# A change to a kernel

A Trainium2 kernel in raw Bass for eight cores. Each change is traced through the code before it is run; then its result is given, and at the end why.

## The inputs

From the reference program:

~~~python
kernel_name = 'mk_macaron_d1_jaxref_1024_81f2fd'
~~~

The reference program's inputs, by name, type and shape, before any split over the cores:

~~~text
L0_attn_hidden_states: float32 [8, 2048, 1024]
L0_attn_Wq: float32 [1024, 1024]
L0_attn_Wk: float32 [1024, 1024]
L0_attn_Wv: float32 [1024, 1024]
L0_attn_Wg1: float32 [128, 1024]
L0_attn_Wg2: float32 [1024, 128]
L0_attn_g_norm_weight: float32 [1024]
L0_attn_Wo: float32 [1024, 1024]
L0_ffn_q_w: float32 [1024, 1024]
L0_ffn_k_w: float32 [1024, 1024]
L0_ffn_v_w: float32 [64, 1024, 128]
L0_ffn_o_w: float32 [64, 128, 1024]
L0_ffn_sel_v_w: float32 [64, 1024]
L0_ffn_sel_o_w: float32 [64, 1024]
L0_ffn_route_scale: float32 [1]
~~~

## The kernel

This version passes the check below. Parts that the changes do not touch are left out, as marked.

~~~python
import contextlib
import numpy as np
import concourse.bass as bass
import concourse.mybir as mybir
from concourse.bass_utils import run_bass_kernel_spmd
F32 = mybir.dt.float32
BF16 = mybir.dt.bfloat16
AF = mybir.ActivationFunctionType
ALU = mybir.AluOpType
AX = mybir.AxisListType
T = 2048
D = 1024
H = 8
E = 8
NT = 16
ND = 8
NCH = 16
EPS_LN = 1e-5
EPS_GLA = 1e-5
SCALE_FFN = float(1.0 / np.sqrt(128.0))
SCALE_GLA = float(128.0 ** -0.5)
NEG_BIG = -1.0e30
class Signal:
    def __init__(self, handle, step):
        self.handle = handle
        self.step = step
        self.n = 0
    def on(self, instruction):
        instruction.then_inc(self.handle, self.step)
        self.n += 1
        return self.n
class Engine:
    def __init__(self, engine):
        self.e = engine
        self.past = {}
    def wait_ge(self, signal, count):
        if count > self.past.get(id(signal), 0):
            self.past[id(signal)] = count
            self.e.wait_ge(signal.handle, count * signal.step)
    def wait_bank(self, freed, bank):
        if bank in freed:
            self.wait_ge(*freed[bank])
COMPUTE_SIGNALS = (
    "cast",
    "ln_var", "ln_veps", "ln_lg", "ln_rstd", "ln_half", "ln_nmr", "ln_xst", "ln_tp", "ln_xn",
    "sel_ps", "sel_ev", "sig", "g_m1", "g_eq1", "g_mk", "g_m2", "g_f", "g_ge", "g_gp",
    "vgate", "ogate",
# ... lines 48 to 55 left out
DMA_SIGNALS = ("ident_in", "const_in", "stg0", "stg1", "gsc0", "gsc1", "gbc", "y_out")
class Pieces:
    def __init__(self):
        self.all = []
        self.groups = {}
    def add(self, name, pieces):
        first = len(self.all)
        for source, dest in pieces:
            self.all.append((source, dest))
        self.groups[name] = (first, len(self.all))
    def last(self, name):
        return self.groups[name][1]
def head_slices(din_t, dst, dst0, h):
    out = []
    for g in range(2):
        v = din_t.ap().rearrange("p (c j) -> p c j", c=ND)
        out.append((v[:, g * 4:(g + 1) * 4, h * 128:(h + 1) * 128],
                    dst[:, dst0 + g * 512:dst0 + (g + 1) * 512].rearrange("p (c j) -> p c j", c=4)))
    return out
def columns(din_t, col0, ncols, dst, dst0):
    return [(din_t.ap()[:, col0 + i * 512:col0 + (i + 1) * 512],
             dst[:, dst0 + i * 512:dst0 + (i + 1) * 512]) for i in range(ncols // 512)]
NSL = H * 4
SPLIT = NSL - 4
def prologue_groups(g):
    return [("sel", g), ("k", 0, g), ("q", 0, g)]
def lead_groups():
    return [("v", 0, i, eg) for i in range(2) for eg in range(2)]
# ... lines 84 to 123 left out
def final_groups():
    for j in range(5, 8):
        yield ("o", NSL - 2, j)
    yield ("den", NSL - 1)
    yield ("ctx", NSL - 1)
    for j in range(8):
        yield ("o", NSL - 1, j)
def bank_numbers():
    banks = {}
    for group in ([g for k in range(4) for g in prologue_groups(k)] + lead_groups()
                  + [g for n in range(NSL) for _, g in slot_groups(n)]
                  + list(final_groups())):
        if group[0] not in ("ctx", "gate"):
            banks[group] = len(banks) % 4
    return banks
NU = 16
def build_program():
    nc = bass.Bass("TRN2", target_bir_lowering=False)
    din = {}
    def inp(name, shape, dtype=F32):
        din[name] = nc.dram_tensor(name, list(shape), dtype, kind="ExternalInput")
# ... lines 145 to 153 left out
    gsc = nc.dram_tensor("gsc", [2 * 4 * 64, 512], BF16)
    y = nc.dram_tensor("y", [128, NT * D], F32, kind="ExternalOutput")
    stk = contextlib.ExitStack()
    def sb(name, part, free, dt):
        return stk.enter_context(nc.sbuf_tensor(name, [part, free], dt))
    def psr(name, part, free, dt):
        return stk.enter_context(nc.psum_tensor(name, [part, free], dt))
    with stk:
        X = sb("X", 128, NT * D, F32)
        XN = sb("XN", 128, ND * T, BF16)
        ARN = sb("ARN", 128, 16384, BF16)
        WA = sb("WA", 128, 8192, BF16)
        WB = sb("WB", 128, 8192, BF16)
        QKW = sb("QKW", 128, 2048, BF16)
        STG = sb("STG", 128, 1024, F32)
        QH = sb("QH", 128, T, BF16)
        KH = sb("KH", 128, T, BF16)
        VH = sb("VH", 128, T, BF16)
        U1 = sb("U1", 128, T, F32)
        EXPT = sb("EXPT", 128, 1024, BF16)
        CTXH = sb("CTXH", 128, 1024, BF16)
        GTM = sb("GTM", 128, NT * 64, F32)
        GOTM = sb("GOTM", 128, NT * 64, BF16)
        GFMH = sb("GFMH", 128, 1024, BF16)
        SCR = sb("SCR", 128, 512, F32)
        SC2 = sb("SC2", 128, 512, F32)
        LNS = sb("LNS", 128, 64, F32)
        IDT = sb("IDT", 128, 128, BF16)
        TRIU = sb("TRIU", 128, 128, BF16)
        ONESB = sb("ONESB", 128, 128, BF16)
        ONESF = sb("ONESF", 128, 128, F32)
        VACC = sb("VACC", 128, 256, F32)
        CTXN = sb("CTXN", 128, 512, BF16)
        ROUTE = sb("ROUTE", 128, 1, F32)
        GNW = sb("GNW", 128, ND, F32)
        PSP = psr("psp", 128, 2048, F32)
        PSB = [PSP[:, i * 512:(i + 1) * 512] for i in range(4)] + [
            psr("psb4", 128, 512, F32)[:, :], psr("psb5", 128, 512, F32)[:, :]]
        PBB = [psr(f"pbb{i}", 128, 1024, BF16) for i in range(2)]
# ... lines 193 to 195 left out
        S.x_in = [Signal(stk.enter_context(nc.semaphore(f"x_in{i}")), 16) for i in range(NT)]
        (S.cast, S.ln_var, S.ln_veps, S.ln_lg, S.ln_rstd, S.ln_half, S.ln_nmr, S.ln_xst, S.ln_tp,
# ... lines 198 to 206 left out
         S.wo_ps, S.wo_add) = (
            Signal(stk.enter_context(nc.semaphore(n)), 1) for n in COMPUTE_SIGNALS)
        S.ident_in, S.const_in, S.stg0, S.stg1, S.gsc0, S.gsc1, S.gbc, S.y_out = (
            Signal(stk.enter_context(nc.semaphore(n)), 16) for n in DMA_SIGNALS)
        S.stg = (S.stg0, S.stg1)
        S.gsc = (S.gsc0, S.gsc1)
        def gla_weights(idx):
            hp, kind = idx // 3, idx % 3
            slot = (idx % 4) * 2048
            if kind < 2:
                src = din[("wk_t", "wq_t")[kind]]
                return (head_slices(src, WA, slot, 2 * hp) + head_slices(src, WA, slot + 1024, 2 * hp + 1))
            src = din["wv_t"].ap().rearrange("p (c j) -> p c j", c=ND)
            return [(src[:, 2 * g:2 * g + 2, hp * 256:(hp + 1) * 256],
                     WA[:, slot + g * 512:slot + (g + 1) * 512].rearrange("p (c j) -> p c j", c=2))
                    for g in range(4)]
        def big_buffer(f, item):
            return (WA[:, :], WB[:, :], ARN[:, 8192:16384])[(item + f) % 3]
        def value_weights(f, h):
            return big_buffer(f, 2 * h - 2 if h else -1)
        def output_weights(f, h):
            return ARN[:, 8192:16384] if (f, h) == (0, 7) else big_buffer(f, 2 * h + 1)
        def value_pieces(f, h):
            return [p for dc in range(ND)
                    for p in columns(din["fv"], dc * H * D + h * 1024, 1024, value_weights(f, h), dc * 1024)]
        def output_pieces(f, h):
            return columns(din["fo"], h * 8192, 8192, output_weights(f, h), 0)
        def head_pieces(h):
            return head_slices(din["fq_t"], QKW, 0, h) + head_slices(din["fk_t"], QKW, 1024, h)
        def slot_loads(f, n):
# ... lines 237 to 248 left out
            elif q4 < 3:
                if h + 2 < H:
                    out.append((("fv0", "fv1")[q4 - 1], f, h + 2))
                elif f == 0 and h + 1 == H:
                    out += [("gw", 2 * q4 - 2), ("gw", 2 * q4 - 1)]
            elif h + 1 < H:
# ... lines 255 to 258 left out
        FSEL = GFMH
# ... lines 260 to 272 left out
            contents["gw", idx] = gla_weights(idx)
        early = ((("fsel", 0), ("qk", 0, 0), ("fv0", 0, 0), ("fv1", 0, 0)),
                 (("fv0", 1, 0), ("fv1", 1, 0), ("qk", 1, 0), ("fsel", 1)))
        P = Pieces()
        for f in range(2):
            for name in early[f]:
                P.add(name, contents[name])
            for n in range(NSL):
                for name in slot_loads(f, n):
                    P.add(name, contents[name])
            if f == 0:
                P.add("wo1", contents["wo1"])
                for idx in range(4, 12):
                    P.add(("gw", idx), contents["gw", idx])
        BANK = bank_numbers()
        def FH(f, h):
            return f * H + h
        def FHQ(f, h, q4):
            return (f * H + h) * 4 + q4
        def GW(hp, kind):
            return ((hp * 3 + kind) % 4) * 2048
        def QS(u, z):
            return QH[:, (u % 2) * 1024 + z * 512:(u % 2) * 1024 + (z + 1) * 512]
        def EK(u, z):
            return (EXPT, CTXH)[u % 2][:, z * 512:(z + 1) * 512]
        def VS(u, i):
            return VH[:, (u % 2) * 1024 + i * 256:(u % 2) * 1024 + (i + 1) * 256]
        def KF(z):
            return U1[:, z * 512:(z + 1) * 512]
        def ZF(z):
            return U1[:, 1024 + z * 512:1024 + (z + 1) * 512]
        def CARRY(z):
            return LNS[:, z:z + 1]
        GNWS = LNS[:, 8:16]
        SSQ = LNS[:, 16:32]
        INV = LNS[:, 32:48]
        GB = (SCR, SC2)
        GTB = GTM[:, :].bitcast(BF16)
        def PTM(z):
            return GTB[:, z * 512:(z + 1) * 512]
        KTT = GTB[:, 1024:2048]
        def SQ(z):
            return GOTM[:, z * 512:(z + 1) * 512]
        def SPB(c):
            return GFMH[:, (c % 2) * 256:(c % 2 + 1) * 256]
        BA = PSB[0:2]
        BSC = PSB[2:4]
        BO = PSB[4:6]
        BKT = PBB[0]
        BST = PBB[1][:, :].bitcast(F32)
        def ES(r):
            return (EXPT[:, 0:512], EXPT[:, 512:1024], CTXH[:, 0:512], CTXH[:, 512:1024])[r % 4]
        UB = U1[:, :].bitcast(BF16)
        LNT = (VH[:, 0:1024], VH[:, 1024:2048], EXPT, CTXH)
        GSCR = ARN[:, 0:4096].bitcast(F32)
        GCTX = ARN[:, 0:4096]
        GBC = ARN[:, 4096:8192]
        RDEN = GOTM[:, :].bitcast(F32)
        DEN = (SCR, SC2)
        BS = PSB[4:6]
        BCTX = (PBB[0][:, :].bitcast(F32), PBB[1][:, :].bitcast(F32))
        def KHB(h):
            return KH[:, :] if h % 2 == 0 else UB[:, 2048:4096]
        def VHB(h):
            return VH[:, :] if h % 2 == 0 else UB[:, 0:2048]
        def QK0(f, wi, g):
            return f * 8 + 2 * g + 1 - wi
        def QKN(f, h, wi, g):
            return (f * (H - 1) + h - 1) * 8 + (1 - wi) * 4 + g
        def SL(f, n):
            return f * NSL + n
        def UZ(u, z):
            return u * 2 + z
        def den_count(f, n, t2):
            done = f * (SPLIT * 15 + (NSL - SPLIT) * 7)
            if n < SPLIT:
                return done + n * 15 + t2
            return done + SPLIT * 15 + (n - SPLIT) * 7 + t2 // 2
        def odd_count(f, n, t2):
            return (f * (NSL - SPLIT) + n - SPLIT) * 8 + (t2 - 1) // 2
        def ODD(n):
            return KH[:, (n % 2) * 1024:(n % 2 + 1) * 1024].bitcast(F32)
        def wait_summed(engine, f, n, t2):
            if n < 0:
                engine.wait_ge(S.den, den_count(f - 1, NSL, 0))
            elif n < SPLIT or t2 % 2 == 0:
                engine.wait_ge(S.den, den_count(f, n, max(1 + n // SPLIT, t2)))
            else:
                engine.wait_ge(S.odd, odd_count(f, n, max(3, t2)))
        def sp_program(e):
            sp = Engine(e)
            def load_x(i):
                S.x_in[i].on(sp.e.dma_start(X[:, i * D:(i + 1) * D], din["x"].ap()[:, i * D:(i + 1) * D]))
# ... lines 366 to 373 left out
        def pool_program(e):
            gp = Engine(e)
            def cast_piece(p):
                gp.wait_ge(S.stg[p % 2], p // 2 + 1)
                S.cast.on(gp.e.tensor_copy(P.all[p][1], STG[:, (p % 2) * 512:(p % 2 + 1) * 512]))
            def cast(name):
                for p in range(*P.groups[name]):
                    cast_piece(p)
            def wait_free(name):
                kind = name[0] if isinstance(name, tuple) else name
                if kind == "fv0":
# ... lines 385 to 389 left out
                    else:
                        gp.wait_ge(S.o_ps, FHQ(name[1], h - 1, 3) * 8 + 8)
                elif kind == "fo0" and name[2] == 0:
                    gp.wait_ge(S.wo_ps, 32 * name[1])
                elif kind == "fo0":
# ... lines 395 to 418 left out
            for f in range(2):
                if f == 1:
                    gp.wait_ge(S.vp_ps, NU * 2)
                    cast(("fv0", 1, 0))
                    cast(("fv1", 1, 0))
                    gp.wait_ge(S.gp_ps, NU * 2)
                    cast(("qk", 1, 0))
                    gp.wait_ge(S.oc_ps, NU * 2)
                    gp.wait_ge(S.spb, NU * 4)
                    cast(("fsel", 1))
                else:
# ... lines 430 to 449 left out
        def pe_program(e):
            pe = Engine(e)
            freed = {}
            def mm(out, lhsT, rhs, start, stop):
                return pe.e.matmul(out, lhsT, rhs, start=start, stop=stop, skip_group_check=True)
            def norm_tile(ln, i):
                pe.wait_ge(S.ident_in, 1)
                pe.wait_ge(S.ln_xst, ln * NT + i + 1)
                pe.wait_bank(freed, ("t", i % 2))
                for dc in range(ND):
                    last = pe.e.transpose(PBB[i % 2][:, dc * 128:(dc + 1) * 128],
                                          LNT[i % 4][:, dc * 128:(dc + 1) * 128],
                                          IDT[:, :])
                S.ln_tp.on(last)
                freed[("t", i % 2)] = (S.ln_xn, ln * NT + i + 1)
            def select_gates(f, g):
                b = BANK["sel", g]
# ... lines 467 to 518 left out
            def output_group(f, n, j):
                b = BANK["o", n, j]
                tl, dh = j // 2, j % 2
                w = output_weights(f, n // 4)
                pe.wait_ge(S.gctx, SL(f, n) * 4 + tl + 1)
                pe.wait_ge(S.cast, P.last(("fo1", f, n // 4)))
                pe.wait_bank(freed, b)
                for x in range(E):
                    last = mm(PSB[b], GCTX[:, x * 512 + tl * 128:x * 512 + (tl + 1) * 128],
                              w[:, x * 1024 + dh * 512:x * 1024 + (dh + 1) * 512], x == 0, x == E - 1)
                S.o_ps.on(last)
                freed[b] = (S.o_ev, SL(f, n) * 8 + j + 1)
            def group(f, g):
                if g[0] == "sel":
                    select_gates(f, g[1])
                elif g[0] in ("q", "k"):
                    head_group(f, "qk".index(g[0]), g[1], g[2])
                elif g[0] == "v":
                    expert_group(f, g[1], g[2], g[3])
                elif g[0] == "gt":
                    gate_transposes(f, g[1])
                elif g[0] == "den":
                    denominators(f, g[1])
                elif g[0] == "o":
                    output_group(f, g[1], g[2])
            def scores(f, r):
                n, t2 = r // NT, r % NT
                h, q4 = n // 4, n % 4
                if h == 0:
                    pe.wait_ge(S.qk0_ev, QK0(f, 1, t2 // 4) + 1)
                    pe.wait_ge(S.qk0_ev, QK0(f, 0, q4) + 1)
                else:
                    pe.wait_ge(S.qk_ev, QKN(f, h, 1, t2 // 4) + 1)
                    pe.wait_ge(S.qk_ev, QKN(f, h, 0, q4) + 1)
                pe.wait_bank(freed, 4 + r % 2)
                S.s_ps.on(mm(BS[r % 2], KHB(h)[:, t2 * 128:(t2 + 1) * 128],
                             QH[:, q4 * 512:(q4 + 1) * 512], True, True))
                freed[4 + r % 2] = (S.es, f * NSL * NT + r + 1)
            def context(f, r):
                n, t2 = r // NT, r % NT
                h = n // 4
                pe.wait_ge(S.es, f * NSL * NT + r + 1)
                pe.wait_ge(S.vh, FH(f, h) * NT + t2 + 1)
                if t2 == 0:
                    pe.wait_bank(freed, ("t", n % 2))
                last = mm(BCTX[n % 2], VHB(h)[:, t2 * 128:(t2 + 1) * 128], ES(r), t2 == 0, t2 == NT - 1)
                if t2 == NT - 1:
                    S.ctx_ps.on(last)
                    freed[("t", n % 2)] = (S.cs, SL(f, n) + 1)
            def ffn(f):
                for i in range(NT):
                    norm_tile(2 * f, i)
                    if i >= 4 and i % 4 < 3:
                        group(f, prologue_groups(i // 4 - 1)[i % 4])
                for g in prologue_groups(3) + lead_groups():
                    group(f, g)
                scores(f, 0)
                scores(f, 1)
                for n in range(NSL):
                    placed = slot_groups(n)
                    for t2 in range(NT):
                        r = n * NT + t2
                        if r + 2 < NSL * NT:
                            scores(f, r + 2)
                        for at, g in placed:
                            if at == t2:
                                group(f, g)
                        context(f, r)
                for g in final_groups():
                    group(f, g)
            def key_group(u, z):
                hp, q4 = u // 4, u % 4
                pe.wait_ge(S.cast, P.last(("gw", hp * 3)))
                pe.wait_bank(freed, z)
                w0 = GW(hp, 0) + z * 1024
                for dc in range(ND):
                    last = mm(BA[z], WA[:, w0 + dc * 128:w0 + (dc + 1) * 128],
                              XN[:, dc * T + q4 * 512:dc * T + (q4 + 1) * 512], dc == 0, dc == ND - 1)
                S.kp_ps.on(last)
                freed[z] = (S.ke, UZ(u, z) + 1)
            def query_group(u, z):
                hp, q4 = u // 4, u % 4
                pe.wait_ge(S.cast, P.last(("gw", hp * 3 + 1)))
                pe.wait_bank(freed, z)
                w0 = GW(hp, 1) + z * 1024
                for dc in range(ND):
                    last = mm(BA[z], WA[:, w0 + dc * 128:w0 + (dc + 1) * 128],
                              XN[:, dc * T + q4 * 512:dc * T + (q4 + 1) * 512], dc == 0, dc == ND - 1)
                S.qp_ps.on(last)
                freed[z] = (S.pq_ev, UZ(u, z) + 1)
            def value_group(u, g):
                hp, q4 = u // 4, u % 4
                pe.wait_ge(S.cast, P.last(("gw", hp * 3 + 2)))
                pe.wait_bank(freed, 2 + g)
                w0 = GW(hp, 2)
                for tl in range(2):
                    t0 = q4 * 512 + (2 * g + tl) * 128
                    for dc in range(ND):
                        last = mm(BSC[g][:, tl * 256:(tl + 1) * 256], XN[:, dc * T + t0:dc * T + t0 + 128],
                                  WA[:, w0 + dc * 256:w0 + (dc + 1) * 256], dc == 0, dc == ND - 1)
                S.vp_ps.on(last)
                freed[2 + g] = (S.vev, UZ(u, g) + 1)
            def gate_group(u, z):
                hp, q4 = u // 4, u % 4
                h = 2 * hp + z
                pe.wait_ge(S.cast, P.last("wg2"))
                pe.wait_ge(S.g1_ev, q4 + 1)
                pe.wait_bank(freed, z)
                S.gp_ps.on(mm(BA[z], QKW[:, 1024 + h * 128:1024 + (h + 1) * 128],
                              G1[:, q4 * 512:(q4 + 1) * 512], True, True))
                freed[z] = (S.gb, UZ(u, z) + 1)
# ... lines 630 to 646 left out
            def chunk(u, j):
                first = u % 4 == 0 and j == 0
                c = slice(j * 128, (j + 1) * 128)
                for z in range(2):
# ... lines 651 to 657 left out
                        pe.wait_ge(S.spb, u * 4 + j)
                        last = mm(BO[z][:, c], SPB(u * 4 + j - 1)[:, zc], QS(u, z)[:, c], False, True)
                    if j == 3:
                        S.oc_ps.on(last)
                        freed[4 + z] = (S.sqb, UZ(u, z) + 1)
                pe.wait_ge(S.ktt, u + 1)
                if first:
                    pe.wait_bank(freed, ("t", 1))
                for z in range(2):
                    zc = slice(z * 128, (z + 1) * 128)
                    last = mm(BST[:, zc], KTT[:, (z * 4 + j) * 128:(z * 4 + j + 1) * 128],
                              VS(u, j)[:, zc], first and z == 0, True)
                S.st_ps.on(last)
                freed[("t", 1)] = (S.spb, u * 4 + j + 1)
            def squares(u):
                pe.wait_bank(freed, 2)
                for j in range(4):
                    for z in range(2):
                        pe.wait_ge(S.sqb, UZ(u, z) + 1)
                        last = mm(BSC[0][:, j:j + 1], SQ(z)[:, j * 128:(j + 1) * 128], ONESB[:, 0:1],
                                  j == 0 and z == 0, True)
                S.sq_ps.on(last)
                freed[2] = (S.ssq, u + 1)
            def output_job(i, dh):
                n = i * 2 + dh
                pe.wait_ge(S.og, UZ(12 + i // 4, 1) + 1)
                pe.wait_ge(S.cast, P.last("wo1"))
                pe.wait_bank(freed, n % 4)
                for hh in range(H):
                    last = mm(PSB[n % 4], ARN[:, hh * T + i * 128:hh * T + (i + 1) * 128],
                              WB[:, hh * 1024 + dh * 512:hh * 1024 + (dh + 1) * 512], hh == 0, hh == H - 1)
                S.wo_ps.on(last)
                freed[n % 4] = (S.wo_add, n + 1)
            def gla():
                pe.wait_ge(S.cast, P.last("wg1"))
                for i in range(6):
                    norm_tile(1, i)
                for g in range(4):
                    for i in range(4 * g + 6, min(4 * g + 10, NT)):
                        norm_tile(1, i)
                    pe.wait_ge(S.ln_xn, NT + 4 * g + 4)
                    pe.wait_bank(freed, g % 2)
                    for dc in range(ND):
                        last = mm(BA[g % 2], QKW[:, dc * 128:(dc + 1) * 128],
                                  XN[:, dc * T + g * 512:dc * T + (g + 1) * 512], dc == 0, dc == ND - 1)
                    S.g1_ps.on(last)
                    freed[g % 2] = (S.g1_ev, g + 1)
                for z in range(2):
                    key_group(0, z)
                for z in range(2):
                    query_group(0, z)
                for g in range(2):
                    value_group(0, g)
                for u in range(NU):
                    more = u + 1 < NU
                    for z in range(2):
                        gate_group(u, z)
                    chunk_scores(u)
                    if more:
                        key_group(u + 1, 0)
                    chunk(u, 0)
                    if more:
                        key_group(u + 1, 1)
                    chunk(u, 1)
                    if u > 0:
                        squares(u - 1)
                    if more:
                        query_group(u + 1, 0)
                    chunk(u, 2)
                    if more:
                        query_group(u + 1, 1)
                    chunk(u, 3)
                    if more:
                        for g in range(2):
                            value_group(u + 1, g)
                for i in range(NT):
                    if i == 4:
                        squares(NU - 1)
                    for dh in range(2):
                        output_job(i, dh)
            ffn(0)
            gla()
            ffn(1)
        def act_program(e):
            act = Engine(e)
            def normalize_tile(ln, i):
                act.wait_ge(S.ln_nmr, ln * 4 + i // 4 + 1)
                act.wait_ge(S.ln_tp, ln * NT + (i - 3 if i > 3 else 0))
                S.ln_xst.on(act.e.activation(LNT[i % 4][:, :], X[:, i * D:(i + 1) * D],
                                             AF.Identity, bias=LNS[:, 32 + i:33 + i],
                                             scale=LNS[:, 48 + i:49 + i]))
            def deviation(ln, g):
                i0 = 4 * g
                rstd = LNS[:, 48 + i0:52 + i0]
                act.wait_ge(S.ln_veps, ln * 4 + g + 1)
                S.ln_lg.on(act.e.activation(rstd, rstd, AF.Ln))
                act.wait_ge(S.ln_lg, ln * 4 + g + 1)
                S.ln_rstd.on(act.e.activation(rstd, rstd, AF.Exp, scale=-0.5))
                act.wait_ge(S.ln_rstd, ln * 4 + g + 1)
            def evict_group(f, g):
                act.wait_ge(S.sel_ps, f * 4 + g + 1)
                S.sel_ev.on(act.e.copy(
                    U1[:, :].rearrange("p (s x) -> p s x", s=2)[:, :, g * 256:(g + 1) * 256].rearrange(
                        "p s (t c) -> p t s c", t=4),
                    PSB[BANK["sel", g]].rearrange("p (t s c) -> p t s c", t=4, s=2)))
                for wi in (1, 0):
                    act.wait_ge(S.qk_ps, f * H * 8 + 2 * g + 2 - wi)
                    S.qk0_ev.on(act.e.copy((QH, KH)[wi][:, g * 512:(g + 1) * 512],
                                           PSB[BANK["qk"[wi], 0, g]]))
            def sigmoid(f, k):
                act.wait_ge(S.sel_ev, f * 4 + 2 * k + 2)
                logits = U1[:, :].rearrange("p (s x) -> p s x", s=2)[:, :, k * 512:(k + 1) * 512]
                S.sig.on(act.e.activation(logits, logits, AF.Sigmoid))
            def reciprocal_denominators(f, n):
                act.wait_ge(S.dn_ps, SL(f, n) + 1)
                act.wait_ge(S.cs, SL(f, n))
                S.lden.on(act.e.activation(RDEN, PSB[BANK["den", n]], AF.Ln))
                act.wait_ge(S.lden, SL(f, n) + 1)
                S.rden.on(act.e.activation(RDEN, RDEN, AF.Exp, scale=-1.0))
            def store_gates(f, g):
                act.wait_ge(S.gt_ev, f * 4 + g + 1)
                row = (f * 4 + g) * 64
                S.gsc[g % 2].on(act.e.dma_start(gsc.ap()[row:row + 64, :],
                                                GFMH[0:64, (g % 2) * 512:(g % 2 + 1) * 512]))
            def spread_gates(f, n):
                h, q4 = n // 4, n % 4
                act.wait_ge(S.gsc[q4 % 2], f * 2 + q4 // 2 + 1)
                act.wait_ge(S.gctx, SL(f, n) * 4)
                row = (f * 4 + q4) * 64 + h * 8
                run = gsc.ap()[row:row + 8, :].rearrange("x t -> (x t)")
                S.gbc.on(act.e.dma_start(GBC, run.partition_broadcast(128)))
            def ffn(f):
                for g in range(4):
                    deviation(2 * f, g)
                    normalize_tile(2 * f, 4 * g)
                    normalize_tile(2 * f, 4 * g + 1)
                    if g > 1:
                        evict_group(f, g - 2)
                    normalize_tile(2 * f, 4 * g + 2)
                    normalize_tile(2 * f, 4 * g + 3)
                sigmoid(f, 0)
                evict_group(f, 2)
                evict_group(f, 3)
                sigmoid(f, 1)
                for n in range(NSL):
                    for t2 in range(NT):
                        r = SL(f, n) * NT + t2
                        act.wait_ge(S.s_ps, r + 1)
                        if t2 >= 4:
                            wait_summed(act, f, n, t2 - 4)
                        else:
                            wait_summed(act, f, n - 1, t2 + 12)
                        S.es.on(act.e.activation(ES(r), BS[r % 2], AF.Exp, scale=SCALE_FFN))
                        if t2 == 4 and n > 0:
                            reciprocal_denominators(f, n - 1)
                        if n == 0 and t2 in (11, 12):
                            store_gates(f, t2 - 11)
                        if n == 1 and t2 in (1, 2):
                            store_gates(f, t2 + 1)
                        if t2 == (8 if n else 13):
                            spread_gates(f, n)
                reciprocal_denominators(f, NSL - 1)
            def front(u):
                for z in range(2):
                    act.wait_ge(S.kp_ps, UZ(u, z) + 1)
                    act.wait_ge(S.kcp, UZ(u - 1, z) + 1)
                    act.wait_ge(S.ksc, UZ(u - 1, z) + 1)
                    S.ke.on(act.e.activation(KF(z), BA[z], AF.Exp))
                for z in range(2):
                    act.wait_ge(S.kcy, UZ(u, z) + 1)
                    S.klz.on(act.e.activation(ZF(z), ZF(z), AF.Ln))
                for z in range(2):
                    act.wait_ge(S.klz, UZ(u, z) + 1)
                    S.kiz.on(act.e.activation(ZF(z), ZF(z), AF.Exp, scale=-1.0))
            def inverse(q4):
                act.wait_ge(S.iv, q4 + 1)
                S.ivl.on(act.e.activation(INV[:, q4 * 4:(q4 + 1) * 4], INV[:, q4 * 4:(q4 + 1) * 4], AF.Ln))
                act.wait_ge(S.ivl, q4 + 1)
                S.inv.on(act.e.activation(INV[:, q4 * 4:(q4 + 1) * 4], INV[:, q4 * 4:(q4 + 1) * 4],
                                          AF.Exp, scale=-0.5))
            def queries(u):
                for z in range(2):
                    act.wait_ge(S.qp_ps, UZ(u, z) + 1)
                    S.pq_ev.on(act.e.activation(QS(u, z), BA[z], AF.Silu))
            def gla():
                for g in range(4):
                    deviation(1, g)
                    for i in range(4 * g, 4 * g + 4):
                        normalize_tile(1, i)
                front(0)
                queries(0)
                for u in range(NU):
                    for z in range(2):
                        act.wait_ge(S.gp_ps, UZ(u, z) + 1)
                        act.wait_ge(S.og, UZ(u - 1, z) + 1)
                        S.gb.on(act.e.activation(GB[z][:, 0:512], BA[z], AF.Silu))
                    if u + 1 < NU:
                        front(u + 1)
                    if u >= 13:
                        inverse(u - 13)
                    if u + 1 < NU:
                        queries(u + 1)
                    for z in range(2):
                        act.wait_ge(S.oc_ps, UZ(u, z) + 1)
                        act.wait_ge(S.og, UZ(u, z) + 1)
                        act.wait_ge(S.sq_ps, u)
                        S.sqb.on(act.e.activation(SQ(z), BO[z], AF.Square, scale=SCALE_GLA))
                inverse(3)
            S.ident_in.on(act.e.dma_start(IDT[:, :], din["ident"].ap()))
            for i in (0, 2, 4, 5, 6, 7, 8, 10, 12, 14):
                S.x_in[i].on(act.e.dma_start(X[:, i * D:(i + 1) * D], din["x"].ap()[:, i * D:(i + 1) * D]))
            for nm, dst in (("triu", TRIU), ("onesb", ONESB), ("onesf", ONESF),
                            ("route", ROUTE), ("gnw", GNW)):
                S.const_in.on(act.e.dma_start(dst[:, :], din[nm].ap()))
            ffn(0)
            gla()
            ffn(1)
            for i in range(NT):
                q4, tl = i // 4, i % 4
                act.wait_ge(S.o_ev, FHQ(1, H - 1, q4) * 8 + tl * 2 + 2)
                S.y_out.on(act.e.dma_start(y.ap()[:, i * D:(i + 1) * D], X[:, i * D:(i + 1) * D]))
            act.wait_ge(S.y_out, NT)
        def dve_program(e):
            dve = Engine(e)
            v = dve.e
            def statistics(ln, i):
                if ln == 0:
                    dve.wait_ge(S.x_in[i], 1)
                elif ln == 1:
                    dve.wait_ge(S.o_ev, FHQ(0, H - 1, i // 4) * 8 + (i % 4) * 2 + 2)
                else:
                    dve.wait_ge(S.wo_add, 2 * i + 2)
                st = SCR[:, (i % 2) * 12:(i % 2) * 12 + 12]
                dve.wait_ge(S.ln_var, ln * NT + i - 1)
                v.bn_stats(st[:, 0:6], X[:, i * D:i * D + 512])
                n = S.ln_half.on(v.bn_stats(st[:, 6:12], X[:, i * D + 512:(i + 1) * D]))
                dve.wait_ge(S.ln_half, n)
                S.ln_var.on(v.bn_aggr(LNS[:, 2 * i:2 * i + 2], st))
            def variance(ln, g):
                i0 = 4 * g
                mv = LNS[:, 2 * i0:2 * i0 + 8].rearrange("p (i k) -> p i k", k=2)
                rstd = LNS[:, 48 + i0:52 + i0].rearrange("p (i k) -> p i k", k=1)
                dve.wait_ge(S.ln_var, ln * NT + i0 + 4)
                S.ln_veps.on(v.tensor_scalar(rstd, mv[:, :, 1:2], EPS_LN, None, ALU.add))
            def shift(ln, g):
                i0 = 4 * g
                mv = LNS[:, 2 * i0:2 * i0 + 8].rearrange("p (i k) -> p i k", k=2)
                nmr = LNS[:, 32 + i0:36 + i0].rearrange("p (i k) -> p i k", k=1)
                rstd = LNS[:, 48 + i0:52 + i0].rearrange("p (i k) -> p i k", k=1)
                dve.wait_ge(S.ln_rstd, ln * 4 + g + 1)
                S.ln_nmr.on(v.scalar_tensor_tensor(nmr, mv[:, :, 0:1], -1.0, rstd, ALU.mult, ALU.mult))
            def place_tile(ln, i):
                dve.wait_ge(S.ln_tp, ln * NT + i + 1)
                dst = XN.ap().rearrange("p (c t) -> p c t", c=ND)[:, :, i * 128:(i + 1) * 128]
                S.ln_xn.on(v.tensor_copy(dst, PBB[i % 2].ap().rearrange("p (c q) -> p c q", c=ND)))
            def layernorm(ln):
                for i in range(4):
                    statistics(ln, i)
                variance(ln, 0)
                shift(ln, 0)
                for g in range(4):
                    for k in range(4):
                        if g < 3:
                            statistics(ln, 4 * g + 4 + k)
                        place_tile(ln, 4 * g + k)
                    if g < 3:
                        variance(ln, g + 1)
                        shift(ln, g + 1)
            def gates(f, half, k):
                done, to = ((S.vgate, GTM), (S.ogate, GOTM))[half]
                dve.wait_ge(S.sig, f * 2 + k + 1)
                if f == 0 and half == 0 and k == 0:
                    dve.wait_ge(S.const_in, 5)
                p, mk, ge = (b[:, :].rearrange("p (g e) -> p g e", e=8) for b in (
                    U1[:, half * 1024 + k * 512:half * 1024 + (k + 1) * 512], GSCR[:, 0:512], GSCR[:, 512:1024]))
                m1, m2, w = (SC2[:, j * 64:(j + 1) * 64] for j in range(3))
                m13, m23, w3 = (m.rearrange("p (g o) -> p g o", o=1) for m in (m1, m2, w))
                dve.wait_ge(S.g_m1, S.g_m1.on(v.reduce_max(m13, p, AX.X)))
                dve.wait_ge(S.g_eq1, S.g_eq1.on(
                    v.tensor_tensor(mk, p, m13.to_broadcast([128, 64, 8]), ALU.is_equal)))
                dve.wait_ge(S.g_mk, S.g_mk.on(
                    v.scalar_tensor_tensor(mk, mk, NEG_BIG, p, ALU.mult, ALU.add)))
                dve.wait_ge(S.g_m2, S.g_m2.on(v.reduce_max(m23, mk, AX.X)))
                dve.wait_ge(S.g_f, S.g_f.on(v.tensor_tensor(w, m1, m2, ALU.add)))
                dve.wait_ge(S.g_ge, S.g_ge.on(
                    v.tensor_tensor(ge, p, m23.to_broadcast([128, 64, 8]), ALU.is_ge)))
                dve.wait_ge(S.g_f, S.g_f.on(v.tensor_scalar(w, w, 1e-9, None, ALU.max)))
                n = S.g_gp.on(v.tensor_tensor(ge, ge, p, ALU.mult))
                dve.wait_ge(S.g_f, S.g_f.on(v.reciprocal(w, w)))
                dve.wait_ge(S.g_f, S.g_f.on(
                    v.tensor_tensor(w, w, ROUTE[:, 0:1].to_broadcast([128, 64]), ALU.mult)))
                dve.wait_ge(S.g_gp, n)
                done.on(v.tensor_tensor(to[:, k * 512:(k + 1) * 512].rearrange("p (g e) -> p g e", e=8), ge,
                                        w3.to_broadcast([128, 64, 8]), ALU.mult))
            def evict_gates(f, g):
                dve.wait_ge(S.gt_ps, f * 4 + g + 1)
                dve.wait_ge(S.gsc[g % 2], f * 2 + g // 2)
                S.gt_ev.on(v.tensor_copy(GFMH[0:64, (g % 2) * 512:(g % 2 + 1) * 512],
                                         PSB[BANK["gt", g]].bitcast(BF16)[0:64, 0:512]))
            def evict_head(f, wi, h, g):
                dve.wait_ge(S.qk_ps, FH(f, h) * 8 + (1 - wi) * 4 + g + 1)
                dst = QH[:, :] if wi == 0 else KHB(h)
                if wi == 0:
                    dve.wait_ge(S.s_ps, (SL(f, (h - 1) * 4 + g) + 1) * NT)
                S.qk_ev.on(v.tensor_copy(dst[:, g * 512:(g + 1) * 512], PSB[BANK["qk"[wi], h, g]]))
            def value_tile(f, h, i):
                n = (FH(f, h) * NT + i) * 8
                vacc = (VACC[:, 0:128], VACC[:, 128:256])
                dve.wait_ge(S.vh, FH(f, h) * NT + i)
                dve.wait_ge(S.vgate, f * 2 + i // 8 + 1)
# ... lines 968 to 980 left out
            def gated_context(f, n):
                m = SL(f, n)
                dve.wait_ge(S.rden, m + 1)
                dve.wait_ge(S.ctx_ps, m + 1)
                dve.wait_ge(S.gctx, m * 4)
                S.cs.on(v.tensor_tensor(CTXN[:, :], BCTX[n % 2], RDEN, ALU.mult))
                dve.wait_ge(S.cs, m + 1)
                dve.wait_ge(S.gbc, m + 1)
                dve.wait_ge(S.o_ps, m * 8)
            def gate_context(tl):
                c = slice(tl * 128, (tl + 1) * 128)
                S.gctx.on(v.tensor_tensor(
                    GCTX.rearrange("p (x t) -> p x t", x=E)[:, :, c],
                    CTXN[:, c].rearrange("p (o t) -> p o t", o=1).to_broadcast([128, E, 128]),
                    GBC.rearrange("p (x t) -> p x t", x=E)[:, :, c], ALU.mult))
            def add_odd(f, n, t2):
                r = SL(f, n) * NT + t2
                dve.wait_ge(S.es, r + 1)
                if t2 == 3:
                    dve.wait_ge(S.dn_ps, SL(f, n) - 1)
                    S.odd.on(v.tensor_tensor(ODD(n), ES(r - 2), ES(r), ALU.add))
                else:
                    dve.wait_ge(S.odd, odd_count(f, n, t2) - 1)
                    S.odd.on(v.tensor_tensor(ODD(n), ODD(n), ES(r), ALU.add))
            def join_sums(f, n):
                dve.wait_ge(S.den, den_count(f, n, 14))
                dve.wait_ge(S.odd, odd_count(f, n, 15))
                S.odd.on(v.tensor_tensor(ODD(n), ODD(n), DEN[n % 2][:, 0:512], ALU.add))
            def out_add(f, n, j):
                ti, dh = (n % 4) * 4 + j // 2, j % 2
                dve.wait_ge(S.o_ps, SL(f, n) * 8 + j + 1)
                x = X[:, ti * D + dh * 512:ti * D + (dh + 1) * 512]
                S.o_ev.on(v.scalar_tensor_tensor(x, PSB[BANK["o", n, j]], 0.5, x, ALU.mult, ALU.add))
            def group(f, g):
                if g[0] == "gate":
                    gates(f, g[1], g[2])
                elif g[0] in ("q", "k"):
                    evict_head(f, "qk".index(g[0]), g[1], g[2])
                elif g[0] == "v" and g[3] == 1:
                    value_tile(f, g[1], g[2])
                elif g[0] == "gt":
                    evict_gates(f, g[1])
                elif g[0] == "ctx":
                    gated_context(f, g[1])
                    if g[1] < SPLIT:
                        for tl in range(4):
                            gate_context(tl)
                elif g[0] == "o":
                    out_add(f, g[1], g[2])
            def ffn(f):
                layernorm(2 * f)
                gates(f, 0, 0)
                for g in lead_groups():
                    group(f, g)
                for n in range(SPLIT):
                    for _, g in slot_groups(n):
                        group(f, g)
                for n in range(SPLIT, NSL):
                    placed = slot_groups(n)
                    for t2 in range(NT):
                        for at, g in placed:
                            if at == t2:
                                group(f, g)
                        if t2 % 2 and t2 > 1:
                            add_odd(f, n, t2)
                        if n > SPLIT and 4 <= t2 < 8:
                            gate_context(t2 - 4)
                    join_sums(f, n)
                for g in final_groups():
                    group(f, g)
                    if g[0] == "ctx":
                        for tl in range(4):
                            gate_context(tl)
# ... lines 1054 to 1059 left out
                                              CARRY(z) if u % 4 else 0.0, ALU.mult, ALU.add))
                S.kcp.on(v.tensor_copy(EK(u, z), KF(z)))
                dve.wait_ge(S.ksc, UZ(u, z) + 1)
                S.kcy.on(v.tensor_copy(CARRY(z), ZF(z)[:, 511:512]))
            def normalize_query(u, z):
                dve.wait_ge(S.kiz, UZ(u, z) + 1)
                dve.wait_ge(S.pq_ev, UZ(u, z) + 1)
                S.qm.on(v.tensor_tensor(QS(u, z), QS(u, z), ZF(z), ALU.mult))
            def evict_values(u, g):
                dve.wait_ge(S.vp_ps, UZ(u, g) + 1)
                S.vev.on(v.tensor_copy(VH[:, (u % 2) * 1024 + g * 512:(u % 2) * 1024 + (g + 1) * 512], BSC[g]))
            def state_copy(u, j):
                dve.wait_ge(S.st_ps, u * 4 + j + 1)
                S.spb.on(v.tensor_copy(SPB(u * 4 + j), BST[:, 0:256]))
            def sum_squares(u):
                hp, q4 = u // 4, u % 4
                ssq = SSQ[:, q4 * 4:(q4 + 1) * 4]
                dve.wait_ge(S.sq_ps, u + 1)
                if hp == 0:
                    S.ssq.on(v.tensor_copy(ssq, BSC[0][:, 0:4]))
                else:
                    dve.wait_ge(S.ssq, u - 3)
                    S.ssq.on(v.tensor_tensor(ssq, ssq, BSC[0][:, 0:4], ALU.add))
                if hp == 3:
                    dve.wait_ge(S.ssq, u + 1)
                    S.iv.on(v.tensor_scalar(INV[:, q4 * 4:(q4 + 1) * 4], ssq, 1.0 / D, EPS_GLA,
                                            ALU.mult, ALU.add))
            def output_add(i, dh):
                n = i * 2 + dh
                dve.wait_ge(S.wo_ps, n + 1)
                dve.wait_ge(S.inv, i // 4 + 1)
                x = X[:, i * D + dh * 512:i * D + (dh + 1) * 512]
                S.wo_add.on(v.scalar_tensor_tensor(x, PSB[n % 4], INV[:, i:i + 1], x, ALU.mult, ALU.add))
            def gla():
                layernorm(1)
                dve.wait_ge(S.ln_xn, 2 * NT)
                S.gnws.on(v.tensor_scalar(GNWS, GNW[:, :], SCALE_GLA, None, ALU.mult))
                for g in range(4):
                    dve.wait_ge(S.g1_ps, g + 1)
                    S.g1_ev.on(v.tensor_copy(G1[:, g * 512:(g + 1) * 512], BA[g % 2]))
                for z in range(2):
                    scan(0, z)
                for z in range(2):
                    normalize_query(0, z)
                for g in range(2):
                    evict_values(0, g)
                for u in range(NU):
                    more = u + 1 < NU
                    dve.wait_ge(S.kt_ps, u + 1)
                    S.ktt.on(v.tensor_copy(KTT, BKT[:, :]))
                    for z in range(2):
                        dve.wait_ge(S.sc_ps, UZ(u, z) + 1)
                        S.ptm.on(v.tensor_tensor(
                            PTM(z).rearrange("p (j t) -> p j t", j=4),
                            BSC[z].rearrange("p (j t) -> p j t", j=4),
                            TRIU[:, :].rearrange("p (o t) -> p o t", o=1).to_broadcast([128, 4, 128]), ALU.mult))
                    state_copy(u, 0)
                    if more:
                        scan(u + 1, 0)
                    state_copy(u, 1)
                    if more:
                        scan(u + 1, 1)
                    if u > 0:
                        sum_squares(u - 1)
                    state_copy(u, 2)
                    state_copy(u, 3)
                    for z in range(2):
                        h = (u // 4) * 2 + z
                        o = ARN[:, h * T + (u % 4) * 512:h * T + (u % 4 + 1) * 512]
                        dve.wait_ge(S.oc_ps, UZ(u, z) + 1)
                        dve.wait_ge(S.gb, UZ(u, z) + 1)
                        dve.wait_ge(S.gnws, 1)
                        S.og.on(v.scalar_tensor_tensor(o, BO[z], GNWS[:, h:h + 1], GB[z][:, 0:512],
                                                       ALU.mult, ALU.mult))
                    if more:
                        evict_values(u + 1, 0)
                        for z in range(2):
                            normalize_query(u + 1, z)
                        evict_values(u + 1, 1)
                for i in range(NT):
                    if i == 4:
                        sum_squares(NU - 1)
                    for dh in range(2):
                        output_add(i, dh)
            ffn(0)
            gla()
            ffn(1)
        with nc.Block() as blk:
            @blk.tensor
            def _(t):
                pe_program(t)
            @blk.vector
            def _(v):
                dve_program(v)
            @blk.scalar
            def _(s):
                act_program(s)
            @blk.gpsimd
            def _(g):
                pool_program(g)
            @blk.sync
            def _(s):
                sp_program(s)
    return nc
def _prep_host(inputs):
    import ml_dtypes
    f = np.ascontiguousarray
    x = np.asarray(inputs["L0_attn_hidden_states"], dtype=np.float32)
    def fm_w(wt):
        w = np.asarray(wt, dtype=np.float32).T
        din_, dout = w.shape
        return f(w.reshape(din_ // 128, 128, dout).transpose(1, 0, 2).reshape(128, -1))
    shared = {
        "wq_t": fm_w(inputs["L0_attn_Wq"]),
        "wk_t": fm_w(inputs["L0_attn_Wk"]),
        "wv_t": fm_w(inputs["L0_attn_Wv"]),
        "wg1_t": fm_w(inputs["L0_attn_Wg1"]),
# ... lines 1177 to 1204 left out
def kernel(**inputs):
    in_maps = _prep_host(inputs)
    nc = build_program()
    res = run_bass_kernel_spmd(nc, in_maps, core_ids=list(range(8)))
    outs = []
    for r in res.results:
        yb = np.asarray(r["y"])
        outs.append(yb.reshape(128, NT, D).transpose(1, 0, 2).reshape(T, D))
    return np.stack(outs, axis=0)
~~~

## The check

Each version is built for the chip and then run in the instruction-level simulator with its race detector on. The run must end, and the outputs must be finite and agree with the reference within bounds. A version can fail by a data race, a semaphore race, a deadlock, NaN or inf, wrong values, a read of memory that it has not written, or a refusal by the build. The simulator fills memory that was never written with NaN and refuses most reads of bytes that still belong to an earlier tile. The race detector takes semaphore waits and drains, with what follows from them, as order. Queue order serves between TensorE's matmuls and transposes, except in the row-tile case below; on another engine it does not order a compute instruction's write after an earlier compute instruction's read, whatever the distance. It also counts as data races, when nothing orders them, two engines on one PSUM bank and 32-partition quadrant, reads included; two matmuls from different row tiles of one tiling mode into one bank and quadrant; and two Pool instructions in which different Q7 cores both read or both write the same 16 partitions, the cores being counted from each operand's start partition. A wait on an engine's compute instruction covers its earlier compute instructions. Most reads of SBUF or PSUM bytes last written under another tensor's name are refused, padding included.

## Change 1, to the kernel above

~~~diff
--- before.py
+++ after.py
@@ -303,6 +303,10 @@
             return U1[:, 1024 + z * 512:1024 + (z + 1) * 512]
         def CARRY(z):
             return LNS[:, z:z + 1]
+        MV = VACC[:, 0:32]
+        NMR = VACC[:, 32:48]
+        RSTD = VACC[:, 48:64]
+        STATS = (VACC[:, 64:76], VACC[:, 76:88])
         GNWS = LNS[:, 8:16]
         SSQ = LNS[:, 16:32]
         INV = LNS[:, 32:48]
@@ -567,6 +571,8 @@
                     freed[("t", n % 2)] = (S.cs, SL(f, n) + 1)
             def ffn(f):
                 for i in range(NT):
+                    if f == 1 and i < 8:
+                        output_tile(i + 8)
                     norm_tile(2 * f, i)
                     if i >= 4 and i % 4 < 3:
                         group(f, prologue_groups(i // 4 - 1)[i % 4])
@@ -688,6 +694,11 @@
                               WB[:, hh * 1024 + dh * 512:hh * 1024 + (dh + 1) * 512], hh == 0, hh == H - 1)
                 S.wo_ps.on(last)
                 freed[n % 4] = (S.wo_add, n + 1)
+            def output_tile(i):
+                if i == 4:
+                    squares(NU - 1)
+                for dh in range(2):
+                    output_job(i, dh)
             def gla():
                 pe.wait_ge(S.cast, P.last("wg1"))
                 for i in range(6):
@@ -730,11 +741,8 @@
                     if more:
                         for g in range(2):
                             value_group(u + 1, g)
-                for i in range(NT):
-                    if i == 4:
-                        squares(NU - 1)
-                    for dh in range(2):
-                        output_job(i, dh)
+                for i in range(8):
+                    output_tile(i)
             ffn(0)
             gla()
             ffn(1)
@@ -744,11 +752,10 @@
                 act.wait_ge(S.ln_nmr, ln * 4 + i // 4 + 1)
                 act.wait_ge(S.ln_tp, ln * NT + (i - 3 if i > 3 else 0))
                 S.ln_xst.on(act.e.activation(LNT[i % 4][:, :], X[:, i * D:(i + 1) * D],
-                                             AF.Identity, bias=LNS[:, 32 + i:33 + i],
-                                             scale=LNS[:, 48 + i:49 + i]))
+                                             AF.Identity, bias=NMR[:, i:i + 1],
+                                             scale=RSTD[:, i:i + 1]))
             def deviation(ln, g):
-                i0 = 4 * g
-                rstd = LNS[:, 48 + i0:52 + i0]
+                rstd = RSTD[:, 4 * g:4 * g + 4]
                 act.wait_ge(S.ln_veps, ln * 4 + g + 1)
                 S.ln_lg.on(act.e.activation(rstd, rstd, AF.Ln))
                 act.wait_ge(S.ln_lg, ln * 4 + g + 1)
@@ -887,23 +894,21 @@
                     dve.wait_ge(S.o_ev, FHQ(0, H - 1, i // 4) * 8 + (i % 4) * 2 + 2)
                 else:
                     dve.wait_ge(S.wo_add, 2 * i + 2)
-                st = SCR[:, (i % 2) * 12:(i % 2) * 12 + 12]
+                st = STATS[i % 2]
                 dve.wait_ge(S.ln_var, ln * NT + i - 1)
                 v.bn_stats(st[:, 0:6], X[:, i * D:i * D + 512])
                 n = S.ln_half.on(v.bn_stats(st[:, 6:12], X[:, i * D + 512:(i + 1) * D]))
                 dve.wait_ge(S.ln_half, n)
-                S.ln_var.on(v.bn_aggr(LNS[:, 2 * i:2 * i + 2], st))
+                S.ln_var.on(v.bn_aggr(MV[:, 2 * i:2 * i + 2], st))
             def variance(ln, g):
-                i0 = 4 * g
-                mv = LNS[:, 2 * i0:2 * i0 + 8].rearrange("p (i k) -> p i k", k=2)
-                rstd = LNS[:, 48 + i0:52 + i0].rearrange("p (i k) -> p i k", k=1)
-                dve.wait_ge(S.ln_var, ln * NT + i0 + 4)
+                mv = MV[:, 8 * g:8 * g + 8].rearrange("p (i k) -> p i k", k=2)
+                rstd = RSTD[:, 4 * g:4 * g + 4].rearrange("p (i k) -> p i k", k=1)
+                dve.wait_ge(S.ln_var, ln * NT + 4 * g + 4)
                 S.ln_veps.on(v.tensor_scalar(rstd, mv[:, :, 1:2], EPS_LN, None, ALU.add))
             def shift(ln, g):
-                i0 = 4 * g
-                mv = LNS[:, 2 * i0:2 * i0 + 8].rearrange("p (i k) -> p i k", k=2)
-                nmr = LNS[:, 32 + i0:36 + i0].rearrange("p (i k) -> p i k", k=1)
-                rstd = LNS[:, 48 + i0:52 + i0].rearrange("p (i k) -> p i k", k=1)
+                mv = MV[:, 8 * g:8 * g + 8].rearrange("p (i k) -> p i k", k=2)
+                nmr = NMR[:, 4 * g:4 * g + 4].rearrange("p (i k) -> p i k", k=1)
+                rstd = RSTD[:, 4 * g:4 * g + 4].rearrange("p (i k) -> p i k", k=1)
                 dve.wait_ge(S.ln_rstd, ln * 4 + g + 1)
                 S.ln_nmr.on(v.scalar_tensor_tensor(nmr, mv[:, :, 0:1], -1.0, rstd, ALU.mult, ALU.mult))
             def place_tile(ln, i):
@@ -912,11 +917,15 @@
                 S.ln_xn.on(v.tensor_copy(dst, PBB[i % 2].ap().rearrange("p (c q) -> p c q", c=ND)))
             def layernorm(ln):
                 for i in range(4):
+                    if ln == 2:
+                        add_tile(i + 4)
                     statistics(ln, i)
                 variance(ln, 0)
                 shift(ln, 0)
                 for g in range(4):
                     for k in range(4):
+                        if ln == 2 and g < 2:
+                            add_tile(4 * g + 8 + k)
                         if g < 3:
                             statistics(ln, 4 * g + 4 + k)
                         place_tile(ln, 4 * g + k)
@@ -1090,6 +1099,11 @@
                 dve.wait_ge(S.inv, i // 4 + 1)
                 x = X[:, i * D + dh * 512:i * D + (dh + 1) * 512]
                 S.wo_add.on(v.scalar_tensor_tensor(x, PSB[n % 4], INV[:, i:i + 1], x, ALU.mult, ALU.add))
+            def add_tile(i):
+                if i == 4:
+                    sum_squares(NU - 1)
+                for dh in range(2):
+                    output_add(i, dh)
             def gla():
                 layernorm(1)
                 dve.wait_ge(S.ln_xn, 2 * NT)
@@ -1136,11 +1150,8 @@
                         for z in range(2):
                             normalize_query(u + 1, z)
                         evict_values(u + 1, 1)
-                for i in range(NT):
-                    if i == 4:
-                        sum_squares(NU - 1)
-                    for dh in range(2):
-                        output_add(i, dh)
+                for i in range(4):
+                    add_tile(i)
             ffn(0)
             gla()
             ffn(1)
~~~

### Trace

**Step 1. Hunks in order.**
- New views in VACC: `MV` 0:32, `NMR` 32:48, `RSTD` 48:64, `STATS` 64:76 and 76:88.
- PE `ffn`: for f == 1 and i < 8, `output_tile(i + 8)` is issued before `norm_tile`. It touches PSB[0..3], ARN, WB, `wo_ps` and `freed[0..3]`.
- PE: new `output_tile`, with `squares(15)` at i == 4. `gla` now issues only tiles 0 to 7.
- ACT: `normalize_tile` and `deviation` read and write `NMR`/`RSTD` in VACC instead of LNS.
- DVE `statistics`, `variance`, `shift`: SCR and LNS give way to VACC.
- DVE `layernorm`: for ln == 2, `add_tile(i + 4)` for i = 0..3, then `add_tile(4*g + 8 + k)` for g = 0, 1. It touches `wo_add`, `inv`, `iv`, `ssq` and X.
- DVE: new `add_tile`. `gla` keeps tiles 0 to 3.

**Step 2. VACC as the new home.** VACC is 256 fp32 wide and the highest column used is 87, so all views are in range. The operands stay fp32 in SBUF, and the `[P,1]` bias and scale are legal for ACTIVATE. In each layernorm `bn_stats` writes `STATS`, `bn_aggr` writes `MV`, and `variance` writes `RSTD` before ACT reads it. `shift` writes `NMR` before `normalize_tile` waits `ln_nmr`. Every byte is written before it is read, under the name VACC.

Can `value_tile` still be using VACC when `layernorm(1)` starts? Its body is partly left out. `statistics(1, 0)` waits `o_ev` at FHQ(0,7,0)*8+2, a DVE increment after head 7's value tiles, since `context` needs `S.vh` for all 16 of them. A wait on that instruction covers earlier DVE reads. In the other direction, `value_tile` comes after `place_tile(ln, 15)`, which waits `ln_tp`, which follows every `ln_xst`; ACT's reads of NMR and RSTD are therefore ordered first.

**Step 3. INV, SSQ and CARRY in LNS.** The adds now run inside `layernorm(2)`, so INV (LNS 32:48) has to survive it. LN no longer writes LNS at all, so it does. `add_tile(12)` needs `inv` 4, set by ACT's `inverse(3)`, which waits `iv` 4. That comes from `sum_squares(15)` in `add_tile(4)`, issued at i = 0 of `layernorm(2)`. ACT runs `inverse(3)` before `deviation(2, 0)`, so this chain has no cycle.

**Step 4. The moved `squares(15)`.** It writes PSB[2] after `wait_bank(freed, 2)`, whose latest entry there is `(wo_add, 7)` from n = 6. DVE does n = 6 in `add_tile(3)`. Then n = 10 waits `(ssq, 16)`, which `add_tile(4)` supplies before its own adds. No stall arises.

**Step 5. LNT, ARN and XN against late output jobs.** `normalize_tile(2, 0)` writes VH after `ln_nmr` 9, hence after `add_tile(7)`, hence after PE's tile 7 and all its chunks. GSCR in ARN is written by `gates`, after the whole layernorm and so after every `wo_ps`. In `gla`, XN is read only by groups that precede the output jobs. These overlaps are ordered. For the upper half of ARN, `fo0` at h == 0 waits `wo_ps` 32 for f = 1; other reload waits, WB's among them, lie in `wait_free`, partly left out.

**Step 6. First trips of the interleave.** PE in `gla` issues n = 0..15. DVE does tiles 0 to 3, then 4 to 7 with statistics 0 to 3, then `variance(2,0)` and `shift(2,0)`.
- PE i = 0: tile 8, n = 16 on bank 0 waits `wo_add` 13, n = 17 on bank 1 waits 14. Both are supplied by `add_tile(6)`. `norm_tile(2, 0)` then waits `ln_xst` 33.
- DVE g = 0: adds 8 to 11, statistics 4 to 7, places 0 to 3; then variance 1 and shift 1.
- PE i = 3: tile 11 is n = 22, 23 on banks 2, 3. All are satisfied.

**Step 7. Middle trips, where prologue groups share the banks.** For i >= 4 and i % 4 < 3 PE also issues `prologue_groups(i // 4 - 1)[i % 4]`. `bank_numbers` numbers the prologue first: sel 0 → bank 0, k 0 → bank 1, q 0 → bank 2, sel 1 → bank 3. Output jobs use n % 4.
- i = 4: tile 12, n = 24 (bank 0) and 25 (bank 1); norm 4; then sel 0 in bank 0. DVE's `add_tile(12)` at g = 1, k = 0 frees bank 0, so sel 0 can run.
- i = 5: tile 13, n = 26, 27 on banks 2, 3, freed by `add_tile(11)`; norm 5; then k 0 in bank 1.
- i = 6: tile 14, n = 28 on bank 0 and n = 29 on bank 1. Bank 0 now holds sel 0.

Who frees bank 0? The tail of `select_gates` is left out. The reader is printed: ACT's `evict_group(f, 0)` copies `PSB[BANK["sel", g]]` and increments `sel_ev`. Bank 1's reader is the same function, through `qk0_ev`.

**Step 8. When does ACT reach `evict_group(1, 0)`?** ACT's `ffn` calls it at `if g > 1`, so at g = 2, after `deviation(2, 2)`, which waits `ln_veps` 2*4 + 2 + 1 = 11. Increment 11 is DVE's `variance(2, 2)`, issued after the k loop of g = 1. That loop now contains `add_tile(12)`, `add_tile(13)`, `add_tile(14)` and `add_tile(15)`.

At k = 2, `add_tile(14)` waits `wo_ps` 29, which is PE's n = 28. If n = 28 waits for bank 0's eviction, the cycle is: PE n = 28 waits `sel_ev` 5; ACT waits `ln_veps` 11; DVE waits `wo_ps` 29; PE. There is no other source for any of the three. In the earlier order all `wo_ps` increments preceded the prologue, so no output job ever followed a prologue group in a bank.

**Step 9. Is the unseen bank entry decisive?** Every printed PE producer into these banks ends with `freed[b] = (...)` naming its evictor, and the next user of bank 0 in the prologue (k 1) must likewise wait for sel 0's eviction. If `select_gates` recorded nothing, n = 28 would overwrite bank 0 before ACT's copy. Even then the next case, n = 29 on bank 1 after k 0, has the same shape through `head_group`. The ordinary reading is the wait, hence the stall.

**Step 10. Remaining places.** i = 7 would repeat it: tile 15, n = 30 on bank 2 after q 0. It is never reached. The y output and later FFN waits are not reached either.

**Step 11. Weighing.** The VACC move, INV and squares close. The interleave does not: output tiles 14 and 15 land on banks already given to sel 0, k 0 and q 0, whose eviction on ACT waits for a variance that DVE issues only after adding those tiles. It does not depend on timing. The forecast is a deadlock of PE, ACT and DVE in the second FFN's layernorm.

Verdict before the run: it deadlocks (chance of passing: 4 in 100).

### Result

The version deadlocked.

~~~text
DeadlockException: Deadlock detected!
simulate(): machine quiescent with 5 timeline(s) still parked — deadlock:
  Core 0: DVE waits for PE, PE waits for ACT, ACT waits for DVE.
  Core 0: DVE is stuck at I-22344 (EventSemaphore, just before kernel.py:1101): wo_ps (Sem189) is 28 and must be >= 29. PE I-10223 (Matmult, kernel.py:458) would add 1, but comes 8 instructions after I-10215, where PE is stuck; 3 more instructions would add to it.
  Core 0: PE is stuck at I-10215 (EventSemaphore, just before kernel.py:458): sel_ev (Sem127) is 4 and must be >= 5. ACT I-28438 (TensorCopy, kernel.py:766) would add 1, but comes 11 instructions after I-28427, where ACT is stuck; 3 more instructions would add to it.
  Core 0: ACT is stuck at I-28427 (EventSemaphore, just before kernel.py:760): ln_veps (Sem118) is 10 and must be >= 11. DVE I-22369 (TensorScalarPtr, kernel.py:907) would add 1, but comes 25 instructions after I-22344, where DVE is stuck; 1 more instruction would add to it.
  Core 0: PL is stuck at I-32388 (EventSemaphore, just before kernel.py:382): wo_ps (Sem189) is 28 and must be >= 32. PE I-10223 (Matmult, kernel.py:458) would add 1, but comes 8 instructions after I-10215, where PE is stuck; 3 more instructions would add to it.
  Core 0: SP is stuck at I-35060 (EventSemaphore, just before kernel.py:377): cast (Sem116) is 380 and must be >= 381. PL I-32390 (TensorCopy, kernel.py:382) would add 1, but comes 2 instructions after I-32388, where PL is stuck; 267 more instructions would add to it.
~~~

## Trying a fix

Step 8 found this cycle: DVE lacks `wo_ps` 29, PE `sel_ev` 5, ACT `ln_veps` 11; Pool and SP follow. Tiles 14 and 15 must precede every prologue group. Only `prologue_groups(0)` sits among them, so deferring it to i = 7 also mends banks 1 and 2.

~~~diff
--- before.py
+++ after.py
@@ -575,5 +575,8 @@
                         output_tile(i + 8)
                     norm_tile(2 * f, i)
-                    if i >= 4 and i % 4 < 3:
+                    if f == 1 and i == 7:
+                        for g in prologue_groups(0):
+                            group(f, g)
+                    elif i >= 4 * (f + 1) and i % 4 < 3:
                         group(f, prologue_groups(i // 4 - 1)[i % 4])
                 for g in prologue_groups(3) + lead_groups():
~~~

Tile 14 now waits only for `add_tile(12)`, tile 15 for `add_tile(13)`, and `norm_tile(2, 7)` for `place_tile(2, 5)`; DVE reaches all three. The deferred groups wait for adds 14 and 15 and still precede `norm_tile(2, 8)`, hence ACT's `evict_group(1, 0)`. Group order and counts stay. The remaining risk is a race that the deadlock hid, in the moved VACC views or a left-out reload wait; it looks small. Chance of passing: 88 in 100.

The patched version passed the check.

The pass confirms that group order on PE cures the fault; the patched version was not run on a chip. It delays `sel` 0, `k` 0 and `q` 0 past `norm_tile(2, 7)`, so they no longer stand between tiles 12 and 15. "must precede every prologue group" is too strong: ACT could evict group 0 before `deviation(2, 2)`. "waits only for" is false: `output_job` also waits for `og` and `cast`, both already met, and `norm_tile(2, 7)` also waits for `ln_xst` 40, which ACT supplies before `evict_group(1, 0)`. The "hence" does not follow either: `evict_group(1, 0)` comes after the deferred groups because it waits for `sel_ps` and `qk_ps`, not because of `norm_tile(2, 8)`.

## Why change 1 failed

The rule is in the code: a job that reuses a bank needs the eviction of its last user, and that eviction may not wait on work behind the job. The passing kernel was protected because PE issued all 32 output jobs in `gla`, before any prologue group of `ffn(1)`. A chip would hang too (not run): the Trainium skill's page on debugging hangs names an unsatisfiable set of waits as a usual cause.

The trace in hindsight. The forecast was right, and for the real cause. Step 8 decided it, with step 7's banks; both hold.

Steps 7 and 9 rested on the left-out tail of `select_gates`, and said so. The PE wait on `sel_ev` settles that the bank record exists, so step 9's alternative does not arise. Step 5 left Pool's other reload waits open; the message settles only that Pool waits for `wo_ps` 32, by the printed `fo0` wait or by one that is left out. The patched version passed with the VACC move, the longer life of INV and the moved `squares` in place; no run tested any of them alone.

To carry over. When jobs are moved on one engine between groups that share its PSUM banks, find the evictor of each bank's last user and check that its engine reaches that eviction without waiting on work placed behind the moved job.
